# A change to a kernel

A Trainium2 kernel in raw Bass. Each change is traced through the code before it is run; then its result is given, and at the end why.

## The inputs

From the reference program:

~~~python
kernel_name = 'mk_gnn_resnorm_d4_gnn_r16_6fe312'
~~~

The reference program's inputs, by name, type and shape:

~~~text
x: float32 [6250, 128]
src: int32 [106250]
dst: int32 [106250]
edge_attr_64: float32 [106250, 64]
L0_gnn_W1: float32 [128, 128]
L0_gnn_b1: float32 [128]
L0_gnn_W2: float32 [128, 128]
L0_gnn_b2: float32 [128]
L1_gnn_W1: float32 [128, 128]
L1_gnn_b1: float32 [128]
L1_gnn_W2: float32 [128, 128]
L1_gnn_b2: float32 [128]
L1_gnn_W3: float32 [128, 128]
L1_gnn_b3: float32 [128]
L1_gnn_W4: float32 [128, 128]
L1_gnn_b4: float32 [128]
L2_gnn_Wn: float32 [128, 128]
L2_gnn_bn: float32 [128]
L2_gnn_We: float32 [64, 128]
L2_gnn_be: float32 [128]
L2_gnn_resid: float32 [1, 128]
L3_gnn_W_l0: float32 [128, 128]
L3_gnn_b_l0: float32 [128]
L3_gnn_W_r0: float32 [128, 128]
L3_gnn_W_l1: float32 [128, 128]
L3_gnn_b_l1: float32 [128]
L3_gnn_W_r1: float32 [128, 128]
~~~

## The kernel

This version passes the check below. Parts that the changes do not touch are left out, as marked.

~~~python
import concourse.bass as bass
from concourse import mybir
from contextlib import ExitStack
P = 128
def build(nc, a, out):
    fp32 = mybir.dt.float32
    i32 = mybir.dt.int32
    f16 = mybir.dt.float16
    b16 = mybir.dt.bfloat16
    f8 = mybir.dt.float8e3
    ALU = mybir.AluOpType
    ACT = mybir.ActivationFunctionType
    AX = mybir.AxisListType.X
    ds = bass.ds
    N, D = a["x"].shape
    E, DE = a["edge_attr_64"].shape
    NB = -(-N // P)
    NP = NB * P
    NTAIL = N - (NB - 1) * P
    J = 17
    GE = P * J
    NG = -(-E // GE)
    PTAIL = (E - (NG - 1) * GE) // J
    assert PTAIL * J == E - (NG - 1) * GE
    NT = NG * J
    PADNODE = NP - 1
    QB = 7
    NQ = NB // QB
    QN = QB * P
    UN = QN // 2
# ... lines 31 to 34 left out
    PARTS = [(0, 4, 0), (4, 4, 30), (8, 4, 60), (12, 5, 90)]
    REACH = WIN - PARTS[-1][2]
    PART = [k for k, (_, w, _) in enumerate(PARTS) for _ in range(w)]
    assert len(PART) == J
    CENTRE = 14
    WD = 5
    NW = N // WD
    assert NW * WD == N
    SUBW = 50
    SD_ = WD * SUBW
    NS_ = NW // SUBW
# ... lines 46 to 51 stand in the diff
    KJ = 832
    KL = (E - 127 * KJ)
    assert 0 < KL < KJ
# ... lines 55 to 61 left out
    WA = 2
# ... lines 63 to 67 left out
    assert NW % WB == 0 and P + HC4 <= SLOT
# ... lines 69 to 71 left out
    UNITS = [(2 * u, min(2 * u + 2, NS_)) for u in range(-(-NS_ // 2))]
    NU = len(UNITS)
    PIECES = NB // QB
# ... lines 75 to 80 stand in the diff
    MOST = max(b - a_ for a_, b in zip([0] + BE, BE)) * P
    LNB = 128.0 ** 0.5 * 1.001
    Hd = nc.dram_tensor("h_rows", (NP, D), fp32).ap()
    Gd = nc.dram_tensor("sum_rows", (NP, D), fp32).ap()
    Ed = nc.dram_tensor("attr_rows", (NP, D), fp32).ap()
    dinv_d = nc.dram_tensor("dinv_vec", (NP,), fp32).ap()
# ... lines 87 to 89 left out
    LKC = -(-NT // P)
    LKT = NT - (LKC - 1) * P
    Wd = nc.dram_tensor("attr_sums", (P, NG * P + 2 * MARGIN), fp32).ap()
    lo_d = nc.dram_tensor("source_lanes", (LKC * P, P), f16).ap()
    Ad = nc.dram_tensor("adjacency", (NS_, P, NB * SD_), f8).ap()
    PASSES = ["cnt", "attr"] + list(range(8))
    SELF = [0, 1, 2, 3, 4, 5]
    with ExitStack() as ctx:
        def sb(name, shape, dt=fp32):
            return ctx.enter_context(nc.sbuf_tensor(name, shape, dt))
        def sem(name):
            return ctx.enter_context(nc.semaphore(name))
        XN = sb("XN", [P, NP])
# ... lines 103 to 109 left out
        S5 = sb("S5", [P, 2 * SD_ * QB // 2])
# ... lines 111 to 115 left out
        srcI = sb("srcI", [P, NT], i32)
        dstI = sb("dstI", [P, NT], i32)
        dstF = sb("dstF", [P, NT])
# ... lines 119 to 135 left out
        di = sb("di", [P, 1], i32)
# ... lines 137 to 143 left out
        MX = sb("MX", [P, NU])
# ... lines 145 to 166 left out
        NS = dstI[:, :].bitcast(fp32)
# ... lines 168 to 192 left out
        TF, TG = PJ[0][:, 0:NT], PJ[1][:, 0:NT]
        LOI = D5[:, 0:NT].bitcast(i32)
        HII = PJ[1][:, 0:NT].bitcast(i32)
        LOH = D5[:, NT:NT + (NT + 1) // 2].bitcast(f16)[:, 0:NT]
# ... lines 197 to 200 left out
        LW = J * P // 2
        EWD = J * DE
        OWD = (WIN + (J - 1) * REACH) // 2
        T14 = o + J * WIN
# ... lines 205 to 209 left out
        MK = TB[:, z:z + J * NB4 // 2].bitcast(f16).rearrange("p (j b) -> p j b", b=NB4)
        z += J * NB4 // 2
        WM = TB[:, z:z + J * NB].rearrange("p (j b) -> p j b", b=NB)
        z += J * NB
        Q = TB[:, z:z + 7 * P + 3]
        assert z + 7 * P + 3 <= T14
        z = T14 + 2 * MOST
        NRM, NRT, BND = (TB[:, z + 16 * k:z + 16 * k + 16] for k in range(3))
        LKS = [(0, 10), (10, J)]
        A16 = [t[:, 0:(NB * SD_ + 3) // 4].bitcast(f8)[:, 0:NB * SD_] for t in (HN, HR, TB)]
        HOT0, VAL0 = 6144, 7168
        assert 2 * HOT0 >= NB * SD_ and HOT0 + WB * RINGS * SLOT <= 2 * NP
        assert VAL0 >= RING * SD_ * QB and VAL0 + REP * NWS + HC4 <= 2 * NP
# ... lines 223 to 226 left out
        AHL = [AT[:, o + (2 + k) * EWD:o + (3 + k) * EWD].bitcast(f16).rearrange("p (j f) -> p j f", j=J) for k in range(2)]
        OHW = [TB[:, o + k * OWD:o + (k + 1) * OWD].bitcast(f16) for k in range(2)]
        def reach(j):
            return slice(0, WIN) if j == 0 else slice(PARTS[PART[j]][2], PARTS[PART[j]][2] + REACH)
# ... lines 231 to 239 left out
        LKP = [PS[:, 512 * (5 + k):512 * (5 + k) + (j1 - j0) * NB].rearrange("p (j b) -> p j b", b=NB)
               for k, (j0, j1) in enumerate(LKS)]
# ... lines 242 to 245 left out
        Y0 = [PS[:, 512:512 + QN], PS[:, 1536:1536 + QN]]
# ... lines 247 to 250 left out
        PB, PC = PS[:, 3072:3072 + P], PS[:, 3584:3584 + P]
        s_w = sem("weights_loaded")
        s_cst = sem("constants_ready")
# ... lines 254 to 264 stand in the diff
        s_scrap = sem("scrap")
        s_cn, s_cn2 = sem("cnt_loaded"), sem("cnt_loaded_general")
        s_sq, s_sq2 = sem("cnt_plus_one"), sem("cnt_plus_one_general")
        s_sr, s_sr2 = sem("cnt_root"), sem("cnt_root_general")
        s_deg, s_deg2 = sem("degree_factors"), sem("degree_factors_general")
        s_dv, s_dv2 = sem("factors_stored"), sem("factors_stored_general")
# ... lines 271 to 278 left out
        s_hid, s_tb, s_y, s_yfree = sem("hidden"), sem("TB_ready"), sem("rows"), sem("rows_read")
# ... lines 280 to 307 left out
        s_lo, s_lot, s_los, s_lod = sem("lanes_ready"), sem("lanes_turned"), sem("lanes_staged"), sem("lanes_stored")
        s_bl = [sem("lane_rows_loaded_0"), sem("lane_rows_loaded_1")]
        s_oht, s_lk, s_lkf = sem("lanes_hot"), sem("counts_looked_up"), sem("lookup_free")
# ... lines 311 to 316 stand in the diff
        LAG = {"hidden": {1: 2}, "rows": {1: 4, 2: 2, 3: 2, 4: 1, 5: 1, 6: 1, 7: 1}, "norm": {4: 2, 5: 2, 7: 2},
               "turn": {4: 4, 5: 4, 6: 3}, "second": {4: 5}, "low": {1: 5, 2: 3, 3: 3, 4: 6, 5: 3, 6: 2}}
        SOON = {"turn": {4: 7, 5: 7, 6: 5}, "second": {4: 8}, "low": {4: 9}}
        PAIR = 2 * PIECES
        def turn_of(n):
            i = n % PCS
            return (i % 2, i // 2) if n < PAIR else divmod(i, PIECES)
        def end_of(p, u):
            return PAIR - 2 + u if p == 1 and u < 2 else PCS * (p - 1) + PIECES * u + PIECES - 1
# ... lines 326 to 330 left out
                    at_.setdefault(end_of(p, u) + late, []).append((p, u))
            return at_
        DUE = {step: due(step) for step in LAG}
# ... lines 334 to 343 stand in the diff
            return NS_ + idx(p, u) + 1
        def splits(p, u):
            return 2 * NQ + idx(p, u) + 1
# ... lines 347 to 354 left out
        def slot_cols(u):
            b0, b1 = blocks(u)
            return (b1 - b0) * P
        def node_cols(u):
            b0, b1 = blocks(u)
            return slice(b0 * P, b1 * P)
# ... lines 361 to 371 left out
        def slot_turns(m):
            return len(range(m, PCS, RING))
        TURN_AT = {170: 2, 184: 4, 220: 6, 234: 8}
        WEIGHT_AT = {270: (0, 4), 286: (4, 6)}
        assert WA == 2 and WG == 10
# ... lines 377 to 383 left out
        w_ = 2 * SD_ * QB
        SLOTS = [HR[:, :].bitcast(f8)[:, k * w_:(k + 1) * w_] for k in range(RING)]
        end = slice((NG - 1) * J, NT)
        block = ctx.enter_context(nc.Block())
        def tiles(eng, body):
            with eng.Fori(0, NG - 1) as g:
                with eng.Fori(0, J) as j:
                    body(g, j, g * J + j, P)
            with eng.Fori(0, J) as j:
                body(NG - 1, j, (NG - 1) * J + j, PTAIL)
        def rows(t):
            return t.rearrange("(b p) f -> p b f", p=P)
        def blk(t):
            return t[:, :].rearrange("p (b f) -> p b f", f=P)
# ... lines 398 to 403 stand in the diff
            flags[name] = eng.value_load(flag[0:1, 0:1], min_val=0, max_val=1)
        @block.sync
        def _(sp):
            sp.wait_ge(s_pad, 1)
            with nc.allow_non_contiguous_dma(reason="every 250th index"):
                sp.dma_start(smpI, a["dst"].rearrange("(o r k) -> o r k", o=1, k=RUN)[:, :, 0]).then_inc(s_smp, 16)
# ... lines 410 to 417 stand in the diff
                sp.dma_start(WN[:, k, :], a[w][:, :]).then_inc(s_w, 16)
            for k in range(2):
                sp.dma_start(We2[DE * k:DE * k + DE, :], a["L2_gnn_We"][:, :]).then_inc(s_w, 16)
            with nc.allow_non_contiguous_dma(reason="a bias of 128 words on partitions"):
                for k, b in enumerate(["L0_gnn_b1", "L1_gnn_b1", "L1_gnn_b2", "L1_gnn_b3"]):
                    sp.dma_start(BC[:, k:k + 1], a[b].rearrange("(p o) -> p o", o=1)).then_inc(s_w, 16)
            for k, b in enumerate(["L0_gnn_b2", "L1_gnn_b4", "L2_gnn_bn", "L2_gnn_be", "L3_gnn_b_l0", "L3_gnn_b_l1"]):
# ... lines 425 to 427 left out
            for t, name in ((srcI, "src"), (dstI, "dst")):
                v = t[:, :].rearrange("p (g j) -> p g j", j=J)
                whole = a[name][0:(NG - 1) * GE].rearrange("(g e) -> g e", e=GE)
                for j0, w, _ in PARTS:
                    sp.dma_start(v[:, 0:NG - 1, j0:j0 + w],
                                 whole[:, P * j0:P * (j0 + w)].rearrange("g (p j) -> p g j", j=w)).then_inc(s_idx, 16)
                    e0 = (NG - 1) * GE + PTAIL * j0
                    sp.dma_start(v[0:PTAIL, NG - 1, j0:j0 + w], a[name][e0:e0 + PTAIL * w].rearrange("(p j) -> p j", j=w)).then_inc(s_idx, 16)
            def keep_factors(known, stored):
                with nc.allow_non_contiguous_dma(reason="a word of each node"):
                    sp.wait_ge(known, 1)
                    sp.dma_start(dinv_d.rearrange("(b p) -> p b", p=P), dinv[:, :]).then_inc(stored, 16)
            for s in range(NS_):
# ... lines 441 to 446 left out
                if s == 9:
                    keep_factors(s_deg, s_dv)
# ... lines 449 to 455 left out
            sp.wait_ge(s_dv, 16)
            sp.wait_ge(s_lod, 32)
            read_flag(sp, "sp")
            def tables(p, h, g0):
                sp.dma_start(rows(Hd), h).then_inc(s_tab, 16)
                sp.dma_start(rows(Gd), g0).then_inc(s_tab, 16)
# ... lines 462 to 467 left out
            def attr_tiles():
                with sp.Fori(0, NG - 1) as g:
                    for j0, w, _ in PARTS:
                        with sp.Fori(0, w) as k:
                            attr_tile(g * GE + P * j0, k, w, g * J + j0 + k, P)
                for j0, w, _ in PARTS:
                    with sp.Fori(0, w) as k:
                        attr_tile((NG - 1) * GE + PTAIL * j0, k, w, (NG - 1) * J + j0 + k, PTAIL)
            def general(p):
                h = blk(HR if p else XN)
# ... lines 478 to 480 left out
                sp.wait_ge(*scattered(p, NT))
                if p == 0:
                    sp.wait_ge(s_split, NQ)
                if p == 4:
                    sp.dma_start(blk(HL[0]), rows(Ed)).then_inc(s_agn, 16)
                    sp.wait_ge(s_ax, 2 * NQ)
                sp.dma_start(blk(HL[p % 2]), rows(Gd)).then_inc(s_agn, 16)
# ... lines 488 to 491 left out
            with sp.If(flags["sp"]):
                tables("cnt", ones[:, :].unsqueeze(1).to_broadcast(flat), zero)
                sp.wait_ge(*scattered("cnt", NT))
                with nc.allow_non_contiguous_dma(reason="one word of each row"):
                    sp.dma_start(CN[:, :], rows(Gd)[:, :, 0]).then_inc(s_cn2, 16)
                keep_factors(s_deg2, s_dv2)
                sp.wait_ge(s_dv2, 16)
                sp.dma_start(RB, dinv_d.partition_broadcast(P)).then_inc(s_rb, 16)
# ... lines 500 to 502 left out
                sp.wait_ge(*scattered("attr", NT))
# ... lines 504 to 507 left out
            with sp.Else():
                sp.dma_start(RB, dinv_d.partition_broadcast(P)).then_inc(s_rb, 16)
                for n in range(ALL):
# ... lines 511 to 514 left out
                    if p == 4 and i == 4 * PIECES:
                        sp.wait_ge(s_at, ats(3, NU - 1))
                        for k in range(2):
                            sp.wait_ge(s_ew[k], 16 * len(range(k, NG, 2)))
# ... lines 519 to 525 left out
        def _(pool):
            g_ = nc.gpsimd
            g_.iota(srcK[:, KL:], [[8, KJ - KL]], base=0, channel_multiplier=0)
            g_.memset(dstK[:, KL:], 8191)
            g_.memset(srcI[:, (NG - 1) * J:], 0)
            g_.memset(dstI[:, (NG - 1) * J:], PADNODE)
            g_.memset(XN[:, (NB - 1) * P:], 0.0)
            g_.memset(AT[:, N:], 0.0)
            pool.drain().then_inc(s_pad, 1)
            g_.memset(valid[:, :], 0.0)
            g_.memset(zeros[:, :], 0.0)
            g_.memset(EW[:, :, :], 0.0)
            g_.memset(ones[:, :], 1.0)
            g_.memset(onesB, 1.0)
            g_.memset(O16[:, :], 1.0)
            for p in (1, 6):
                g_.memset(SC[:, p, 0:1], 2.0 ** (CENTRE - 2))
                g_.memset(SC[:, p, 1:2], 2.0 ** (2 - CENTRE) / UNIT)
            pool.drain()
            g_.memset(valid[0:PTAIL, :], 1.0)
            g_.iota(vw[:, :], [[WD * P, WG]], base=0, channel_multiplier=WD, allow_small_or_imprecise_dtypes=True)
            g_.affine_select(out=ident[:, :], in_=ones[:, :], compare_op=ALU.is_equal, fill=0.0, base=0, pattern=[[1, P]], channel_multiplier=-1)
            g_.iota(lane[:, :], [[0, 1]], base=0, channel_multiplier=1, allow_small_or_imprecise_dtypes=True)
            gw3 = gwin.rearrange("p (g j) -> p g j", j=J)
            for j0, w, first in PARTS:
                g_.iota(gw3[:, :, j0:j0 + w], [[P, NG], [0, w]], base=first - MARGIN, channel_multiplier=0,
                        allow_small_or_imprecise_dtypes=True)
            g_.iota(iot[:, :], [[1, WIN]], base=0, channel_multiplier=0, allow_small_or_imprecise_dtypes=True)
            g_.iota(iotC, [[1, HC4]], base=1, channel_multiplier=0, allow_small_or_imprecise_dtypes=True)
            g_.affine_select(out=I16[:, :], in_=O16[:, :], compare_op=ALU.is_equal, fill=0.0, base=0, pattern=[[1, P]], channel_multiplier=-1)
            pool.drain()
            g_.tensor_scalar(U16[:, :], I16[:, :], UNIT, None, ALU.mult).then_inc(s_cst, 1)
            runs = a["dst"].rearrange("(r k) -> r k", k=RUN)
            def first_rows(g):
                g_.indirect_dma_start(out=GW[:, g * RUN:(g + 1) * RUN], out_offset=None, in_=runs,
                                      in_offset=bass.IndirectOffsetOnAxis(ap=rowA[:, g:g + 1], axis=0)).then_inc(s_ga[g >= WA], 16)
            def window_rows(g):
                g_.indirect_dma_start(out=KW[:, g * P:(g + 1) * P], out_offset=None, in_=Td[:, :],
                                      in_offset=bass.IndirectOffsetOnAxis(ap=rowA[:, g:g + 1], axis=0)).then_inc(s_gb[g >= WA], 16)
# ... lines 565 to 580 left out
            g_.tensor_tensor(BR[:, 6, :], BR[:, 6, :], BR[:, 3, :], ALU.subtract)
            pool.drain()
            g_.tensor_tensor(BR[:, 3, :], BR[:, 3, :], BR[:, 2, :], ALU.add)
            pool.drain().then_inc(s_row, 1)
            read_flag(pool, "pool")
            def general(p):
                pool.wait_ge(s_tab, 32 * (PASSES.index(p) + 1))
                def tile(g, j, t, n):
                    pool.wait_ge(s_stage, NT * PASSES.index(p) + t + 1)
                    pool.sem_inc(s_scrap, 1)
# ... lines 591 to 597 stand in the diff
                                          in_=new, in_offset=None, bounds_check=NP - 1,
                                          oob_is_err=False).then_inc(scattered(p, 0)[0], 16)
                tiles(pool, tile)
            def residual_bias(k):
                with pool.Fori(0, NQ) as q:
                    x = XN[:, ds(q * QN, QN)].rearrange("p (b f) -> p b f", f=P)
                    g_.tensor_tensor(x, x, BR[:, k, :].unsqueeze(1).to_broadcast([P, QB, P]), ALU.add)
                pool.drain().then_inc(s_res, 1)
            def bias_1():
                pool.wait_ge(s_split, 2 * NQ)
# ... lines 608 to 612 left out
            with pool.If(flags["pool"]):
                pool.wait_ge(s_un, NS_)
                g_.memset(at, 0.0)
                g_.affine_select(out=low, in_=ones[:, :], compare_op=ALU.is_gt, fill=0.0, base=0,
                                 pattern=[[-1, P]], channel_multiplier=1)
                pool.drain().then_inc(s_low, 1)
                for p in PASSES:
# ... lines 620 to 623 left out
                    general(p)
            with pool.Else():
                def weighted(g):
# ... lines 627 to 635 stand in the diff
        def _(dve):
            v = nc.vector
            def three(ap):
# ... lines 639 to 647 left out
            def measure_lane(cols):
                dve.drain()
                v.tensor_reduce(mx[:, :], MX[:, 0:cols], axis=AX, op=ALU.max).then_inc(s_c1, 1)
            def measure_line(n):
                dve.wait_ge(s_c2, n)
                v.tensor_reduce(m1[:, :], MS[0:1, 0:P], axis=AX, op=ALU.max).then_inc(s_c3, 1)
            def low_x(q):
                cols = slice(q * QN, (q + 1) * QN)
                dve.wait_ge(s_hi, q + 1)
                v.scalar_tensor_tensor(out=LO[0][:, cols], in0=XN[:, cols], scalar=SC[:, 0, 0:1], in1=HI[0][:, cols],
# ... lines 658 to 715 left out
            def count(step):
# ... lines 717 to 728 left out
                elif step in (4, 6):
                    dve.drain()
                    v.tensor_reduce(cd[:, step // 2 - 2, :], W5.rearrange("p (g c) -> p g c", c=P), axis=AX, op=ALU.add)
# ... lines 732 to 741 left out
            def strays(step):
                if step == 0:
                    many()
                    dve.wait_ge(s_idx, 16 * 4 * len(PARTS))
                    v.tensor_tensor(dstF[:, :], dstI[:, :], gwin, ALU.subtract)
                elif step == 1:
                    dve.drain()
                    v.scalar_tensor_tensor(out=TF, in0=dstF[:, :], scalar=0.0, in1=ones[:, 0:1].to_broadcast([P, NT]),
# ... lines 750 to 767 left out
                dve.drain()
            dve.wait_ge(s_cst, 1)
            dve.wait_ge(s_smb, 1)
# ... lines 771 to 782 stand in the diff
            scale_of(0, MS[:, P:P + 1])
            dve.drain().then_inc(s_scale, 1)
            for step in range(8):
# ... lines 786 to 794 left out
            def factors(root_, known):
                dve.wait_ge(root_, 1)
                v.reciprocal(dinv[:, :], SQ[:, :])
                dve.drain()
                v.reciprocal(idg[:, :], c1[:, :])
                v.reciprocal(rc[:, :], c2[:, :])
# ... lines 801 to 827 left out
            for t in range(NW):
# ... lines 829 to 834 left out
                if t in range(12, 12 + 4 * NQ, 4):
# ... lines 836 to 842 left out
                if t == 6 * SUBW + 10:
                    v.tensor_scalar(LOI, srcI[:, :], P - 1, None, ALU.bitwise_and)
# ... lines 845 to 848 left out
                if t == 6 * SUBW + 20:
                    dve.drain()
                    v.tensor_scalar(HII, srcI[:, :], 7, None, ALU.logical_shift_right)
                    v.tensor_copy(CN16, CN[:, :])
                    dve.drain()
                if t in (6 * SUBW + 25, 6 * SUBW + 30):
                    half = slice(0, NT // 2) if t == 6 * SUBW + 25 else slice(NT // 2, NT)
# ... lines 856 to 882 left out
            def general(p):
                def tile(g, j, t, n):
                    m = NT * PASSES.index(p) + t + 1
                    v.tensor_copy(si[:, :], srcI[:, ds(t, 1)])
                    v.tensor_copy(di[:, :], dstI[:, ds(t, 1)])
# ... lines 888 to 900 left out
                        v.tensor_tensor(msg, msg, at, ALU.mult).then_inc(s_m, 1)
                        dve.drain().then_inc(s_held, 1)
                    else:
# ... lines 904 to 910 stand in the diff
                tiles(dve, tile)
            with dve.If(flags["dve"]):
                dve.wait_ge(s_low, 1)
# ... lines 914 to 918 left out
                v.tensor_copy(blk(HN), dinv[:, :].unsqueeze(2).to_broadcast([P, NB, P])).then_inc(s_deg2, 1)
# ... lines 920 to 922 left out
                for q in range(NQ):
                    cols = slice(q * QN, (q + 1) * QN)
                    dve.wait_ge(s_ax, q + 1)
                    v.tensor_copy(AT[:, cols], PS[:, 0:QN]).then_inc(s_axf, 1)
            def spread(t, u):
                b0, b1 = blocks(u)
                return t[:, b0:b1].unsqueeze(2).to_broadcast([P, b1 - b0, P])
            def bias(k, n):
                return BR[:, k, :].unsqueeze(1).to_broadcast([P, n, P])
            def rows_0(q):
                cols = slice(q * QN, (q + 1) * QN)
                y = Y0[q % 2]
                dve.wait_ge(s_y0, q + 1)
                v.tensor_tensor(three(y), three(y), bias(0, QB), ALU.add)
                dve.drain()
                v.scalar_tensor_tensor(out=XN[:, cols], in0=y, scalar=0.0, in1=XN[:, cols], op0=ALU.max, op1=ALU.add).then_inc(s_yb0, 1)
                dve.drain()
                for b in range(q * QB, (q + 1) * QB):
                    v.bn_stats(ST[:, b, :], XN[:, b * P:(b + 1) * P])
                dve.drain()
                for b in range(q * QB, (q + 1) * QB):
                    v.bn_aggr(MV[:, b, :], ST[:, b, :])
                dve.drain()
                bs = slice(q * QB, (q + 1) * QB)
                v.tensor_scalar(VE[:, bs], MV[:, bs, 1], EPS, None, ALU.add).then_inc(s_var0, 1)
            def factors_0(q):
                bs = slice(q * QB, (q + 1) * QB)
                dve.wait_ge(s_sd0, q + 1)
                v.reciprocal(RS[:, bs], SD[:, bs])
# ... lines 952 to 954 left out
            def low_0(q):
                for b in range(q * QB, (q + 1) * QB):
                    cols = slice(b * P, (b + 1) * P)
                    if b == q * QB:
                        dve.wait_ge(s_hi, NQ + q + 1)
                    last = v.scalar_tensor_tensor(out=LO[1][:, cols], in0=XN[:, cols], scalar=c1[:, b:b + 1], in1=HI[1][:, cols],
# ... lines 961 to 964 left out
            for q in range(NQ + 2):
                if q < NQ:
                    rows_0(q)
                if 0 < q <= NQ:
# ... lines 969 to 1010 left out
            def sums(p, u):
# ... lines 1012 to 1016 left out
                b0, b1 = blocks(u)
# ... lines 1018 to 1047 left out
            def leave(p, u):
                b0, b1 = blocks(u)
# ... lines 1050 to 1063 left out
                for b in range(b0, b1):
                    v.bn_stats(ST[:, b, :], XN[:, b * P:(b + 1) * P])
                dve.drain()
                for b in range(b0, b1):
                    v.bn_aggr(MV[:, b, :], ST[:, b, :])
                dve.drain()
                v.tensor_scalar(VE[:, b0:b1], MV[:, b0:b1, 1], EPS, None, ALU.add).then_inc(s_var, 1)
            def normalise(p, u):
                b0, b1 = blocks(u)
                dve.wait_ge(s_sd, normed(p, u))
                v.reciprocal(RS[:, b0:b1], SD[:, b0:b1])
                dve.drain()
                for b in range(b0, b1):
                    x = XN[:, b * P:(b + 1) * P]
                    last = v.tensor_scalar(x, x, MV[:, b, 0:1], RS[:, b:b + 1], ALU.subtract, ALU.mult)
                last.then_inc(s_xn, 1)
            def second(p, u):
                b0, b1 = blocks(u)
                n = b1 - b0
# ... lines 1083 to 1087 left out
                for b in range(b0, b1):
                    x = XN[:, b * P:(b + 1) * P]
# ... lines 1090 to 1092 left out
            def neighbours(p, u):
                b0, b1 = blocks(u)
                n = b1 - b0
# ... lines 1096 to 1099 left out
                for b in range(n):
                    c_ = slice(b * P, (b + 1) * P)
                    last = v.scalar_tensor_tensor(out=t[:, c_], in0=Y[:, c_], scalar=rc[:, b0 + b:b0 + b + 1], in1=t[:, c_],
# ... lines 1103 to 1108 left out
            def low_half(p, u):
                cols = node_cols(u)
                dve.wait_ge(s_hi, splits(p, u))
                v.scalar_tensor_tensor(out=LO[(p + 1) % 2][:, cols], in0=XN[:, cols] if p == 5 else temp(p, u), scalar=SC[:, p + 1, 0:1],
# ... lines 1113 to 1120 left out
            def hot(g):
                dve.wait_ge(s_bl[g % 2], 16 * (g // 2 + 1))
                if g >= 2:
# ... lines 1124 to 1130 stand in the diff
                                HIH[:, g * J:(g + 1) * J, :].unsqueeze(2).to_broadcast([P, J, NB4 // REP, REP]), ALU.is_equal)
                dve.drain()
                for k, (j0, j1) in enumerate(LKS):
                    dve.wait_ge(s_lk, 2 * g + k + 1)
                    v.tensor_tensor(WM[:, j0:j1, :], LKP[k], MK[:, j0:j1, 0:NB], ALU.mult).then_inc(s_lkf, 1)
                dve.drain()
                v.tensor_reduce(NS[:, g * J:(g + 1) * J], WM, axis=AX, op=ALU.add)
                dve.drain()
            def bound(g):
                dve.wait_ge(s_ael[g % 2], 16 * len(PARTS) * (g // 2 + 1))
                v.tensor_reduce(mxe[:, g % 2:g % 2 + 1], AE[g % 2], axis=AX, op=ALU.max, apply_absolute_value=True).then_inc(s_aem, 1)
# ... lines 1142 to 1159 left out
            def hots(g):
                dve.wait_ge(s_eam, g)
                for j in range(J):
                    row = hot_row(g, j)
                    v.tensor_scalar(row, iot[:, 0:row.shape[1]], dstF[:, g * J + j:g * J + j + 1], None, ALU.is_equal)
            def lows(g):
                k = g % 2
                dve.wait_ge(s_ahi, g + 1)
                v.scalar_tensor_tensor(out=AHL[k][:, :, DE:2 * DE], in0=AE[k].rearrange("p (j f) -> p j f", j=J),
                                       scalar=SCE[:, k, 0:1], in1=AHL[k][:, :, 0:DE],
                                       op0=ALU.mult, op1=ALU.subtract).then_inc(s_ahl, 1)
            STEPS = {"rows": rows_read, "norm": normalise, "second": second, "low": low_half}
# ... lines 1172 to 1201 left out
            with dve.Else():
                hot(0)
                for n in range(ALL + TAIL):
                    p, i = n // PCS + 1, n % PCS
                    if n in ENDS:
                        sums(*ENDS[n])
                    for step in ("low", "rows", "norm", "second"):
                        for p_, u in DUE[step].get(n, ()):
                            STEPS[step](p_, u)
                    if n == PAIR - 1:
                        lengths()
                    if n == PAIR:
                        bounds()
                    if p in (2, 3):
# ... lines 1216 to 1226 stand in the diff
                    if n == PCS + 6:
                        scale(0)
                        hots(0)
                        lows(0)
                    if n in EDGES_AT:
                        g = EDGES_AT[n]
                        if g + 1 < NG:
# ... lines 1234 to 1237 left out
                    if n - 2 in EDGES_AT and EDGES_AT[n - 2] + 2 < NG:
                        bound(EDGES_AT[n - 2] + 2)
        @block.scalar
        def _(act):
# ... lines 1242 to 1252 left out
            for q in range(NQ):
# ... lines 1254 to 1256 left out
                cols = slice(q * QN, (q + 1) * QN)
                c.activation(HI[0][:, cols], XN[:, cols], ACT.Copy, scale=SC[:, 0, 0:1]).then_inc(s_hi, 1)
# ... lines 1259 to 1261 left out
            for s in range(NS_):
# ... lines 1263 to 1266 left out
                for k, (i0, i1) in enumerate(EV[:NEA]):
# ... lines 1268 to 1271 left out
                    if k == 2 and s == 6:
                        act.wait_ge(s_sq, 1)
                        c.activation(SQ[:, :], c1[:, :], ACT.Sqrt).then_inc(s_sr, 1)
# ... lines 1275 to 1297 left out
            with act.If(flags["act"]):
                act.wait_ge(s_sq2, 1)
                c.activation(SQ[:, :], c1[:, :], ACT.Sqrt).then_inc(s_sr2, 1)
# ... lines 1301 to 1307 left out
            def root_0(q):
                bs = slice(q * QB, (q + 1) * QB)
                act.wait_ge(s_var0, q + 1)
                c.activation(SD[:, bs], VE[:, bs], ACT.Sqrt).then_inc(s_sd0, 1)
# ... lines 1312 to 1334 left out
            def lengths():
                act.wait_ge(s_nrd, 1)
                c.activation(NRT[:, 0:10], NRM[:, 0:10], ACT.Sqrt).then_inc(s_nrt, 1)
# ... lines 1338 to 1346 left out
            def root(p, u):
                b0, b1 = blocks(u)
                act.wait_ge(s_var, normed(p, u))
                c.activation(SD[:, b0:b1], VE[:, b0:b1], ACT.Sqrt).then_inc(s_sd, 1)
# ... lines 1351 to 1375 left out
            def store(u):
                b0, b1 = blocks(u)
                act.wait_ge(s_xn, normed(7, u))
                if u == NU - 1:
                    act.dma_start(out[(NB - 1) * P:N, :], blk(XN)[0:NTAIL, NB - 1, :]).then_inc(s_out, 16)
                    b1 -= 1
                act.dma_start(rows(out[b0 * P:b1 * P, :]), blk(XN)[:, b0:b1, :]).then_inc(s_out, 16)
            def lanes(g):
                if g >= 2:
                    act.wait_ge(s_oht, g - 1)
                act.dma_start(BL[g % 2], lo_d.rearrange("r p -> (r p)")[g * J * P:(g + 1) * J * P].partition_broadcast(P)).then_inc(s_bl[g % 2], 16)
# ... lines 1387 to 1392 left out
            def edge_store(g):
                n = P if g < NG - 1 else WIN
                act.wait_ge(s_eae, g + 2)
                act.dma_start(Wd[:, P * g:P * g + n], EW[:, g % 2, 0:n]).then_inc(s_ew[g % 2], 16)
            def edge_high(g):
# ... lines 1398 to 1401 left out
                c.activation(AHL[k][:, :, 0:DE], AE[k].rearrange("p (j f) -> p j f", j=J), ACT.Copy,
                             scale=SCE[:, k, 0:1]).then_inc(s_ahi, 1)
            act.wait_ge(s_lod, 32)
            with act.If(flags["act"]):
                for p in range(1, LASTP + 1):
# ... lines 1407 to 1409 left out
                    if p == 4:
                        for q in range(NQ):
                            act.wait_ge(s_ax, NQ + q + 1)
                            c.copy(RB[:, q * QN:(q + 1) * QN], PS[:, 0:QN]).then_inc(s_axf, 1)
# ... lines 1414 to 1431 left out
            with act.Else():
# ... lines 1433 to 1435 left out
                for n in range(ALL + TAIL):
                    p, i = n // PCS + 1, n % PCS
# ... lines 1438 to 1441 left out
                    for p_, u in DUE["rows"].get(n, ()):
# ... lines 1443 to 1451 left out
                    for p_, u in DUE["turn"].get(n, ()):
                        turned(p_, u)
                    for p_, u in DUE["second"].get(n, ()):
# ... lines 1455 to 1466 stand in the diff
                        edge_high(0)
                    if n in EDGES_AT and EDGES_AT[n] + 1 < NG:
                        edge_high(EDGES_AT[n] + 1)
                    if n == PCS + 7:
                        act.wait_ge(s_ahl, 1)
                        load(2)
                    if n - 1 in EDGES_AT:
                        g = EDGES_AT[n - 1]
                        if g + 3 < NG:
# ... lines 1476 to 1479 left out
        def _(pe):
# ... lines 1481 to 1497 left out
            for k, t in enumerate((LF, CF)):
# ... lines 1499 to 1513 left out
            for s in range(NS_):
                done = 0
                for i in range(SUBW):
# ... lines 1517 to 1522 left out
                    if t == 7 * SUBW:
                        pe.wait_ge(s_at, 5)
                        pe.wait_ge(s_lo, 1)
                        for k in range(LKC):
                            n = min(P, NT - k * P)
# ... lines 1528 to 1559 left out
                    if s and i >= LEAD:
                        if i == LEAD:
# ... lines 1562 to 1565 left out
                            if s == 1:
                                pe.wait_ge(s_split, NQ)
# ... lines 1568 to 1590 left out
            def turned_rows(n, t, loaded):
# ... lines 1592 to 1598 left out
                pe.wait_ge(s_axf, n + NQ)
# ... lines 1600 to 1629 left out
            def node_rows(p, u):
                b0, b1 = blocks(u)
# ... lines 1632 to 1656 left out
            def turn(p, u):
                b0, b1 = blocks(u)
# ... lines 1659 to 1669 left out
            def second(p, u):
                b0, b1 = blocks(u)
# ... lines 1672 to 1677 left out
            def general_sums(p, u):
                b0, b1 = blocks(u)
# ... lines 1680 to 1684 left out
            def piece(n):
# ... lines 1686 to 1695 left out
                if u == 0 or n < PAIR:
                    pe.wait_ge(s_split, NQ + j + 1 if p == 1 else splits(p - 1, NEED[j] - 1))
# ... lines 1698 to 1706 left out
            def lookup(g):
                pe.wait_ge(s_oht, g + 1)
                for k, (j0, j1) in enumerate(LKS):
                    if g:
                        pe.wait_ge(s_lkf, 2 * (g - 1) + k + 1)
                    for j in range(j0, j1):
                        last = mm(LKP[k][:, j - j0, :], OHT[g % 2][:, j * P:(j + 1) * P], CN16, start=True)
                    last.then_inc(s_lk, 1)
# ... lines 1715 to 1719 left out
            def edge_group(g):
# ... lines 1721 to 1723 left out
                for j in range(J):
                    last = mm(CH[:, reach(j)], AHL[g % 2][:, j, :], hot_row(g, j), start=j == 0)
                last.then_inc(s_eam, 1)
            STEPS = {"hidden": hidden, "rows": node_rows, "turn": turn, "second": second}
            BEHIND = 3
            EARLY = 2 * (NQ - BEHIND)
# ... lines 1730 to 1733 left out
            with pe.If(flags["pe"]):
# ... lines 1735 to 1740 left out
                for p in range(1, LASTP + 1):
# ... lines 1742 to 1748 left out
                    if p == 4:
                        turned_rows(NQ, HL[0], 5)
# ... lines 1751 to 1756 left out
            with pe.Else():
                node_stage(pieces_between)
                for n in range(EARLY, ALL + TAIL):
                    if n < ALL:
                        piece(n)
                    if n == PAIR - 1:
                        lengths()
                    for step in STEPS:
                        for p_, u in DUE[step].get(n, ()):
                            if step == "rows" and p_ == 5 and u == 0:
                                pe.wait_ge(s_ewl, 16)
                            STEPS[step](p_, u)
                    if n // PCS + 1 in (2, 3) and n % PCS == 4:
                        measured_lane(n // PCS + 1)
                    if n // PCS + 1 in (2, 3) and n % PCS == 5:
                        measured_line(n // PCS + 1)
# ... lines 1773 to 1779 stand in the diff
                        if g + 1 < NG:
                            edge_scale(g + 1)
                        if g == 0:
# ... lines 1783 to 1803 left out
~~~

## The check

Each version is built for the chip and then run in the instruction-level simulator with its race detector on. The run must end, and the outputs must be finite and agree with the reference within bounds. A version can fail by a data race, a semaphore race, a deadlock, NaN or inf, wrong values, a read of memory that it has not written, or a refusal by the build. The simulator fills memory that was never written with NaN and refuses most reads of bytes that still belong to an earlier tile.

## Change 1, to the kernel above

~~~diff
--- before.py
+++ after.py
@@ -46,6 +46,7 @@
     assert NS_ * SUBW == NW
     WG = -(-NW // P)
     HC = NB * WD
+    XPARTS = [(0, 2), (2, 5), (5, NQ)]
     RUN = 250
     NR = E // RUN
     assert NR * RUN == E and NR <= 512
@@ -75,6 +76,7 @@
     RING = 4
     PCS = NU * PIECES
     LASTP = 7
+    NL = 24
     ALL = PCS * LASTP
     TAIL = 8
     BE = [(SD_ * s1) // P for _, s1 in UNITS[:-1]] + [NB]
@@ -254,11 +256,11 @@
         s_idx = sem("indices_loaded")
         s_pad = sem("pads_set")
         s_wt = sem("weights_transposed")
-        s_x = sem("x_loaded")
+        s_x = [sem(f"x_loaded_{k}") for k in range(3)]
         s_tab = sem("tables")
         s_g = {p: sem(f"gathered_{p}") for p in PASSES}
-        s_old = {p: sem(f"old_{p}") for p in PASSES}
         s_stage, s_bc, s_m, s_cmb, s_new = (sem(n) for n in ("staged", "dst_row", "match", "combined", "new"))
+        s_old = [sem(f"old_{k}") for k in range(len(PASSES) // 2)]
         s_sc = [sem(f"scattered_{k}") for k in range(len(PASSES) // 2)]
         s_attr = sem("attr_tile")
         s_held = sem("held")
@@ -311,6 +313,7 @@
         s_nsp, s_nsq, s_ns = sem("source_counts_ready"), sem("source_roots_ready"), sem("source_factors_ready")
         s_ahl, s_eam, s_eae = sem("edge_split"), sem("edges_summed"), sem("edge_sums_added")
         s_scale = sem("scale_ready")
+        s_nsf = [sem(f"source_factors_fetched_{k}") for k in range(2)]
         s_res = sem("residual_ready")
         s_row = sem("bias_rows_ready")
         s_aes, s_ahi = sem("edge_features_scaled"), sem("edge_high_ready")
@@ -334,10 +337,10 @@
         ENDS = {end_of(p, u): (p, u) for p in range(1, LASTP + 1) for u in range(NU)}
         NEED = [next(k + 1 for k in range(NU) if BE[k] >= min(QB * (j + 1), NB)) for j in range(PIECES)]
         EP = [PCS + 8 + g * (2 * PCS - 12) // (NG - 1) for g in range(NG)]
-        LP = [PAIR + 1 + g * (PCS - PAIR - 6) // (NG - 1) for g in range(NG)]
+        LP = [PAIR + 1 + g * (PCS - PAIR - 6) // (NL - 1) for g in range(NL)]
         EDGES_AT = {n: g for g, n in enumerate(EP)}
         LOOK_AT = {n: g for g, n in enumerate(LP)}
-        assert len(EDGES_AT) == NG and len(LOOK_AT) == NG
+        assert len(EDGES_AT) == NG and len(LOOK_AT) == NL
         def idx(p, u):
             return NU * (p - 1) + u
         def ats(p, u):
@@ -398,6 +401,9 @@
         def scattered(p, n):
             i = PASSES.index(p)
             return s_sc[i // 2], 16 * (NT * (i % 2) + n)
+        def fetched(p, n):
+            i = PASSES.index(p)
+            return s_old[i // 2], 16 * (NT * (i % 2) + n)
         flags = {}
         def read_flag(eng, name):
             eng.wait_ge(s_flag, 1)
@@ -410,8 +416,10 @@
             for p0, p1 in ((0, 112), (112, 127)):
                 sp.dma_start(dstK[p0:p1, :], a["dst"][p0 * KJ:p1 * KJ].rearrange("(p j) -> p j", j=KJ)).then_inc(s_keys, 16)
             sp.dma_start(dstK[127:128, 0:KL], a["dst"][127 * KJ:E].rearrange("(o j) -> o j", o=1)).then_inc(s_keys, 16)
-            sp.dma_start(blk(XN)[:, 0:NB - 1, :], rows(a["x"][0:(NB - 1) * P, :])).then_inc(s_x, 16)
-            sp.dma_start(blk(XN)[0:NTAIL, NB - 1, :], a["x"][(NB - 1) * P:N, :]).then_inc(s_x, 16)
+            for k, (q0, q1) in enumerate(XPARTS):
+                b0, b1 = QB * q0, min(QB * q1, NB - 1)
+                sp.dma_start(blk(XN)[:, b0:b1, :], rows(a["x"][b0 * P:b1 * P, :])).then_inc(s_x[k], 16)
+            sp.dma_start(blk(XN)[0:NTAIL, NB - 1, :], a["x"][(NB - 1) * P:N, :]).then_inc(s_x[2], 16)
             for k, w in enumerate(["L0_gnn_W1", "L0_gnn_W2", "L3_gnn_W_l0", "L3_gnn_W_r0", "L3_gnn_W_l1", "L3_gnn_W_r1"]):
                 sp.dma_start(WR[:, k, :], a[w][:, :]).then_inc(s_w, 16)
             for k, w in enumerate(["L1_gnn_W1", "L1_gnn_W2", "L1_gnn_W3", "L1_gnn_W4", "L2_gnn_Wn"]):
@@ -591,7 +599,7 @@
                     g_.indirect_dma_start(out=msg, out_offset=None, in_=Hd[:, :],
                                           in_offset=bass.IndirectOffsetOnAxis(ap=si[:, 0:1], axis=0)).then_inc(s_g[p], 16)
                     g_.indirect_dma_start(out=old, out_offset=None, in_=Gd[:, :],
-                                          in_offset=bass.IndirectOffsetOnAxis(ap=di[:, 0:1], axis=0)).then_inc(s_old[p], 16)
+                                          in_offset=bass.IndirectOffsetOnAxis(ap=di[:, 0:1], axis=0)).then_inc(fetched(p, 0)[0], 16)
                     pool.wait_ge(s_new, NT * PASSES.index(p) + t + 1)
                     pool.sem_inc(s_scrap, 1)
                     g_.indirect_dma_start(out=Gd[:, :], out_offset=bass.IndirectOffsetOnAxis(ap=xi[:, 0:1], axis=0),
@@ -627,9 +635,24 @@
                     e3 = AE[g % 2].rearrange("p (j f) -> p j f", j=J)
                     pool.wait_ge(s_aem, g + 1)
                     g_.tensor_tensor(e3, e3, NS[:, g * J:(g + 1) * J].unsqueeze(2).to_broadcast([P, J, DE]), ALU.mult).then_inc(s_aes, 1)
+                def fetched_by(g):
+                    return 16 * J * ((g - NL) // 2 + 1)
+                def source_factors(g):
+                    if g >= NL + 2:
+                        pool.wait_ge(s_nsf[g % 2], fetched_by(g - 2))
+                    for k in range(g * J, (g + 1) * J):
+                        g_.indirect_dma_start(out=NS[:, k:k + 1], out_offset=None, in_=dinv_d.rearrange("(n o) -> n o", o=1),
+                                              in_offset=bass.IndirectOffsetOnAxis(ap=srcI[:, k:k + 1], axis=0)).then_inc(s_nsf[g % 2], 16)
+                pool.wait_ge(s_idx, 16 * 4 * len(PARTS))
+                pool.wait_ge(s_dv, 16)
+                for g in range(NL, NG):
+                    source_factors(g)
                 bias_1()
                 pool.wait_ge(s_ns, 1)
-                for g in range(NG):
+                for g in range(NL):
+                    weighted(g)
+                for g in range(NL, NG):
+                    pool.wait_ge(s_nsf[g % 2], fetched_by(NL + (NG - 1 - NL - (g - NL) % 2) // 2 * 2 + (g - NL) % 2))
                     weighted(g)
                 bias_5()
         @block.vector
@@ -771,12 +794,14 @@
             find_run(0, WA)
             find_run(WA, WG)
             repeats()
-            dve.wait_ge(s_x, 32)
-            for q in range(3):
-                v.tensor_reduce(MX[:, q:q + 1], XN[:, q * QN:(q + 1) * QN], axis=AX, op=ALU.max, apply_absolute_value=True)
+            def measure_x(k):
+                dve.wait_ge(s_x[k], 32 if k == 2 else 16)
+                for q in range(*XPARTS[k]):
+                    v.tensor_reduce(MX[:, q:q + 1], XN[:, q * QN:(q + 1) * QN], axis=AX, op=ALU.max, apply_absolute_value=True)
+            measure_x(0)
             find_edge(0, WA)
-            for q in range(3, NQ):
-                v.tensor_reduce(MX[:, q:q + 1], XN[:, q * QN:(q + 1) * QN], axis=AX, op=ALU.max, apply_absolute_value=True)
+            measure_x(1)
+            measure_x(2)
             measure_lane(NQ)
             measure_line(1)
             dve.wait_ge(s_c4, 1)
@@ -904,7 +929,7 @@
                         v.tensor_tensor(xi[:, :], far[:, :], dstF[:, ds(t, 1)], ALU.add).then_inc(s_m, 1)
                     dve.wait_ge(s_cmb, m)
                     dve.sem_inc(s_scrap, 1)
-                    dve.wait_ge(s_old[p], 16 * (t + 1))
+                    dve.wait_ge(*fetched(p, t + 1))
                     v.tensor_tensor(new, PC, old, ALU.add).then_inc(s_new, 1)
                     dve.wait_ge(*scattered(p, t + 1))
                     dve.sem_inc(s_scrap, 1)
@@ -1124,7 +1149,7 @@
                     dve.wait_ge(s_lk, 2 * (g - 1))
                 v.tensor_scalar(OHT[g % 2], BL[g % 2], lane[:, 0:1], None, ALU.is_equal).then_inc(s_oht, 1)
             def degrees(g):
-                if g + 1 < NG:
+                if g + 1 < NL:
                     hot(g + 1)
                 v.tensor_tensor(MK.rearrange("p j (b r) -> p j b r", r=REP),
                                 iot[:, 0:NB4].rearrange("p (b r) -> p b r", r=REP).unsqueeze(1).to_broadcast([P, J, NB4 // REP, REP]),
@@ -1216,11 +1241,11 @@
                         measure_steps(p, i)
                     if n in LOOK_AT:
                         degrees(LOOK_AT[n])
-                        if LOOK_AT[n] == NG - 1:
-                            v.tensor_scalar(NS, NS, 1.0, None, ALU.add).then_inc(s_nsp, 1)
+                        if LOOK_AT[n] == NL - 1:
+                            v.tensor_scalar(NS[:, 0:NL * J], NS[:, 0:NL * J], 1.0, None, ALU.add).then_inc(s_nsp, 1)
                     if n == LP[-1] + 1:
                         dve.wait_ge(s_nsq, 1)
-                        v.reciprocal(NS, NS).then_inc(s_ns, 1)
+                        v.reciprocal(NS[:, 0:NL * J], NS[:, 0:NL * J]).then_inc(s_ns, 1)
                     if n == PCS:
                         bound(0)
                         bound(1)
@@ -1455,12 +1480,12 @@
                         high(p_, u)
                     if n == PAIR - 1:
                         lengths()
-                    if n in LOOK_AT and LOOK_AT[n] + 2 < NG:
+                    if n in LOOK_AT and LOOK_AT[n] + 2 < NL:
                         lanes(LOOK_AT[n] + 2)
                     if n == LP[-1] + 1:
                         act.wait_ge(s_nsp, 1)
-                        c.activation(NS, NS, ACT.Sqrt).then_inc(s_nsq, 1)
-                        act.wait_ge(s_lk, 2 * NG)
+                        c.activation(NS[:, 0:NL * J], NS[:, 0:NL * J], ACT.Sqrt).then_inc(s_nsq, 1)
+                        act.wait_ge(s_lk, 2 * NL)
                         load(0)
                         load(1)
                     if n == PCS + 6:
@@ -1773,7 +1798,7 @@
                     if n in LOOK_AT:
                         lookup(LOOK_AT[n])
                     if n == PCS + 1:
-                        pe.wait_ge(s_lkf, 2 * NG)
+                        pe.wait_ge(s_lkf, 2 * NL)
                         edge_scale(0)
                     if n in EDGES_AT:
                         g = EDGES_AT[n]
~~~

### Trace

1. Hunks in order.
   - `XPARTS` is added as three ranges of column groups.
   - `NL = 24` is added.
   - `s_x` becomes three semaphores; `s_old` shrinks from one per pass to one per pair; `s_nsf` (two) is new.
   - `LP` and its assert go from NG to NL points.
   - `fetched(p, n)` is added.
   - The load of `XN` is cut into three DMAs plus the tail.
   - The general gather increments `fetched(p, 0)[0]`.
   - Pool gains `source_factors`, which gathers `dinv_d` into `NS` columns, and a second `weighted` loop.
   - DVE measures x by part; its general wait uses `fetched`.
   - `degrees`, the plus-one, root and reciprocal, `lanes`, and the `s_lk` and `s_lkf` waits shrink to NL.

2. Sizes. `KJ = 832`, RUN 250 and the PTAIL assert give E = 106250, NG = 49, NT = 833, PTAIL = 106. N = 6250 fits the asserts: NB = 49, NQ = 7, NP = 6272, NS_ = 25, NU = 13, PIECES = 7, PCS = 91, PAIR = 14, NTAIL = 106.

3. x parts. Blocks run 0..14, 14..35, then 35..min(49, 48) = 48, and the tail DMA writes block 48 rows 0..105. Does a reduction run ahead of its load? `measure_x(0)` covers q = 0, 1, blocks 0..13, after 16. `measure_x(1)` covers q = 2..4, blocks 14..34, after 16. `measure_x(2)` covers q = 5, 6 and waits 32, both DMAs of `s_x[2]`. The other rows of block 48 come from `g_.memset(XN[:, (NB - 1) * P:], 0.0)`, which precedes `s_pad`, and SP waits for that before its loads. All seven columns of `MX` are written before `measure_lane(NQ)`, which drains first. Each semaphore is waited for only at its full count, so the sharing warning of the Trainium skill (DMA: Bandwidth & Descriptors) is respected. ACT's first read of XN lies beside left-out lines; its scale operand comes from DVE after all three measurements.

4. `fetched`. PASSES has ten entries, so five semaphores. Pass "cnt" counts to 16·833 = 13328, and "attr" waits from 13328 + 16 upward. DVE waits for each tile before `s_new`, and Pool waits `s_new` before the next tile, so increments cannot mix. The top value, 26656, equals that of `s_sc`. Semaphore total: +2, −5, +2, one fewer.

5. Lookup schedule. `LP[g] = 15 + g*71//23` gives 15, 18, 21, ..., 86: distinct, so the assert holds, and `LP[-1]` stays 86. At g = 0 DVE runs `hot(1)`; at g = 1, `hot(2)` waits `s_lk` 2, which is lookup 0. At g = 22, `hot(23)` waits 44, lookups 0..21. At g = 23 no further `hot` runs. ACT's last visible `lanes` is 23, at g = 21. PE's `lookup(23)` needs `s_oht` 24, reached by 24 calls of `hot`. Counts end at `s_lk` 48 and `s_lkf` 48, exactly the new waits `2 * NL`. No wait asks for a missing increment.

6. Root chain. At n = 86 DVE finishes `degrees(23)` with a drain, adds one to columns 0..407 and raises `s_nsp`. ACT takes the root at n = 87 and raises `s_nsq`; DVE's reciprocal waits for it and raises `s_ns`. Pool waits `s_ns` before `weighted(0)`. All 408 columns were written by the 24 reductions.

7. Gather targets. `source_factors` covers g = 24..48, columns 408..832, disjoint from DVE's and ACT's new slices. But `NS = dstI[:, :].bitcast(fp32)`: can a gather overwrite indices still being read or loaded? Pool waits `s_idx` 16·4·4 = 256; the loads are 2 arrays × 4 parts × 2 = 16 DMAs, so 256 is full. DVE's read `v.tensor_tensor(dstF[:, :], dstI[:, :], gwin, ...)` is step 0 of `strays`, and Pool starts in its Else branch after `read_flag`, which waits `s_flag`. The producer of that flag is left out; the printed flow has it choosing between branches on the strays found. The later fast-branch code reads `dstF`, while the `dstI` reads in `general` are in the other branch. No surviving reader is printed.

8. Gather sources. `srcI` is loaded under the same `s_idx`; rows past PTAIL in the last 17 columns hold zero from the memset, a legal index. DVE only reads it for `LOI` and `HII`, so those cannot conflict. `dinv_d` is complete at `s_dv` 16, stored by SP at s = 9, and its other writer is the general branch. As [NP, 1], an index steps one word, so each lane receives the dinv of its own source node. Values: `dinv` is the reciprocal of the root of `c1`, named count plus one, the same formula as the lookup chain. Both sides are fp32, one word per lane.

9. Counts on `s_nsf`. g = 24 and 25 issue at once, 17 DMAs each, +272. At g = 26 Pool waits `s_nsf[0]` ≥ `fetched_by(24)` = 272, the full count of all issued on it. At g = 48 the wait is `fetched_by(46)` = 272·12. The closing wait for even g: NL + 24 = 48, giving 272·13 = 3536 for 13 groups; for odd g: NL + 23 = 47, giving 272·12 = 3264 for 12 groups. Both are exactly reachable totals, so landing of the even groups is complete before `weighted(24)` reads, and of the odd groups before `weighted(25)` reads.

10. Does placing gathers before `bias_1` close a cycle? Pool now waits `s_idx` and `s_dv`. SP raises `s_dv` after DVE's `s_deg`, itself after ACT's `s_sr`; none of these printed steps needs `s_res`. Consumers of `bias_1` merely start later. At most two groups, 34 gathers of 128 words, are outstanding.

11. Legality. Indirect DMA on GpSimd is the path the Trainium skill names, with an SBUF target and DRAM source. One doubt: plain word-wide DMAs elsewhere, such as `BC[:, k:k + 1]`, are wrapped in `allow_non_contiguous_dma`, and this gather is not. Here both last dimensions have step 1, and the printed wrapper concerns `dma_start`. The Trainium skill does not say whether an indirect form is checked, so a small refusal risk stays.

12. Weighing. No certain fault appears. The riskiest new access is the gather into `NS`, over `dstI`; it is closed by the waits on `s_flag`, `s_idx` and `s_dv` before it, and by the `pool.wait_ge(s_nsf[g % 2], ...)` after it. The forecast is a pass, with refusal of the one-word gather as the remaining risk.

Verdict before the run: it passes the check (chance of passing: 82 in 100).

### Result

The version passed the check.

## Why change 1 passed

A near version failed with a semaphore race:

~~~text
SemaphoreRace: Pool (I-2531) waits for semaphore $251 source_factors_fetched >= 272, which can be met by Pool (I-2429) (incremented it to 16), Pool (I-2432) (incremented it to 32), Pool (I-2435) (incremented it to 48), Pool (I-2438) (incremented it to 64), Pool (I-2441) (incremented it to 80), Pool (I-2444) (incremented it to 96), Pool (I-2447) (incremented it to 112), Pool (I-2450) (incremented it to 128), Pool (I-2453) (incremented it to 144), Pool (I-2456) (incremented it to 160), Pool (I-2459) (incremented it to 176), Pool (I-2462) (incremented it to 192), Pool (I-2465) (incremented it to 208), Pool (I-2468) (incremented it to 224), Pool (I-2471) (incremented it to 240), Pool (I-2474) (i [cut]
~~~

From that version to this one (the hunks that bear on the fault; 4 others are left out):

~~~diff
--- before.py
+++ after.py
@@ -314,5 +314,5 @@
         s_ahl, s_eam, s_eae = sem("edge_split"), sem("edges_summed"), sem("edge_sums_added")
         s_scale = sem("scale_ready")
-        s_nsf = sem("source_factors_fetched")
+        s_nsf = [sem(f"source_factors_fetched_{k}") for k in range(2)]
         s_res = sem("residual_ready")
         s_row = sem("bias_rows_ready")
@@ -633,10 +636,12 @@
                     pool.wait_ge(s_aem, g + 1)
                     g_.tensor_tensor(e3, e3, NS[:, g * J:(g + 1) * J].unsqueeze(2).to_broadcast([P, J, DE]), ALU.mult).then_inc(s_aes, 1)
+                def fetched_by(g):
+                    return 16 * J * ((g - NL) // 2 + 1)
                 def source_factors(g):
                     if g >= NL + 2:
-                        pool.wait_ge(s_nsf, 16 * J * (g - NL - 1))
+                        pool.wait_ge(s_nsf[g % 2], fetched_by(g - 2))
                     for k in range(g * J, (g + 1) * J):
                         g_.indirect_dma_start(out=NS[:, k:k + 1], out_offset=None, in_=dinv_d.rearrange("(n o) -> n o", o=1),
-                                              in_offset=bass.IndirectOffsetOnAxis(ap=srcI[:, k:k + 1], axis=0)).then_inc(s_nsf, 16)
+                                              in_offset=bass.IndirectOffsetOnAxis(ap=srcI[:, k:k + 1], axis=0)).then_inc(s_nsf[g % 2], 16)
                 pool.wait_ge(s_idx, 16 * 4 * len(PARTS))
                 pool.wait_ge(s_dv, 16)
@@ -647,6 +652,6 @@
                 for g in range(NL):
                     weighted(g)
-                pool.wait_ge(s_nsf, 16 * J * (NG - NL))
                 for g in range(NL, NG):
+                    pool.wait_ge(s_nsf[g % 2], fetched_by(NL + (NG - 1 - NL - (g - NL) % 2) // 2 * 2 + (g - NL) % 2))
                     weighted(g)
                 bias_5()
~~~

The change could most easily have broken at the throttle on the new gathers. Pool issues groups 24 and 25 unwaited, 17 gathers of +16 each, then waits before group 26.

In the near version all groups increment one `s_nsf`, and `pool.wait_ge(s_nsf, 16 * J * (g - NL - 1))` asks for 272 at g = 26. By then 544 may be on the way, so increments of either group can fill 272. The message reports a race on this wait: `source_factors_fetched >= 272` "can be met by" a long list of Pool increments, which is cut after the one to 240, before any of group 25 would appear. The Trainium skill (DMA: Bandwidth & Descriptors) gives the rule: use one semaphore per in-flight slot, because two DMAs in flight on one semaphore can fill each other's count.

In this version `s_nsf[g % 2]` splits the groups by parity. `pool.wait_ge(s_nsf[g % 2], fetched_by(g - 2))` then asks for everything issued so far on that semaphore: 272 at g = 26, 544 at g = 28, 272·12 = 3264 at g = 48. Only the full set can meet it. The closing waits ask for the totals, 3536 for 13 even groups and 3264 for 12 odd ones, so `weighted` reads landed factors.

On a chip. No chip run of this version is shown, and a pass in the simulator leaves that open.

The trace in hindsight. The forecast was right. Step 9 decided it: it recounted both semaphores, noted that the wait at g = 26 equals "the full count of all issued on it" and found the closing waits to be the totals, which is the property the near version's throttle lacks. Step 3 had cited the same skill rule for `s_x`.

Step 7 rested on left-out lines for the producer of `s_flag` and for any other reader of `dstI`; step 10 on the body of `bias_1`, of which only the first line is printed. Step 8 took the meaning of `c1` from its semaphore name. The pass settles step 11's doubt for this build: the one-word indirect gather is accepted without the wrapper. It also shows that, in the simulated run, no conflict over `dstI` was reported.

To carry over. When a change throttles DMA groups with two in flight, check that each wait asks for the sum of everything issued so far on its semaphore, or that each issued increment it does not count is ordered after those it counts; if another group's increments can fill the count, the groups need separate semaphores or such an order.
